# A change to a kernel

A Trainium2 kernel in raw Bass. Each change is traced through the code before it is run; then its result is given, and at the end why.

## The inputs

The reference program's inputs, by name, type and shape:

~~~text
x: float32 [4, 256, 256]
ctx_512: float32 [4, 256, 64]
g_xattn: float32 [1]
g_ffn: float32 [1]
L0_xattn_W_k: float32 [64, 64]
L0_xattn_b_k: float32 [64]
L0_xattn_ln_gamma: float32 [256]
L0_xattn_ln_beta: float32 [256]
L0_ffn_gate_w: float32 [256, 8]
L0_ffn_gate_b: float32 [8]
L0_ffn_w1: float32 [8, 256, 1024]
L0_ffn_b1: float32 [8, 1024]
L0_ffn_w2: float32 [8, 1024, 256]
L0_ffn_b2: float32 [8, 256]
~~~

## The kernel

This version passes the check below. Parts that the changes do not touch are left out, as marked.

~~~python
from contextlib import ExitStack
import numpy as np
import concourse.bass as bass
from concourse import mybir
ALU = mybir.AluOpType
ACT = mybir.ActivationFunctionType
F32 = mybir.dt.float32
F16 = mybir.dt.float16
BF16 = mybir.dt.bfloat16
I32 = mybir.dt.int32
U32 = mybir.dt.uint32
P = 128
X_SCALE = 2.0 ** 10
W_SCALE = 2.0 ** 10
H_SCALE = 2.0 ** 6
LN_EPS = 1e-5
SIM_EPS = 1e-6
def gated_block(nc, x, ctx_kv, g_xattn, g_ffn, w_k, b_k, ln_gamma, ln_beta,
                gate_w, gate_b, w1, b1, w2, b2, out):
    B, S, D = x.shape
    C = ctx_kv.shape[2]
    E, _, F = w1.shape
    N = B * S
    TT = N // P
    HB = S // P
    DC = D // P
# ... lines 27 to 40 stand in the diff
            return es.enter_context(nc.sbuf_tensor(name, shape, dt))
        def sem(name):
            return es.enter_context(nc.semaphore(name))
        bank = [es.enter_context(nc.psum_tensor(f"bank{i}", [P, 512], F32)) for i in range(8)]
        whi = sb("whi", [P, E, 2, CH], F16)
        wlo = sb("wlo", [P, E, 2, CH], F16)
        stage = sb("stage", [P, STG, CH], F32)
# ... lines 48 to 54 stand in the diff
        kv = sb("kv", [P, TT, C], F32)
        pT = sb("pT", [P, DC, S], F32)
        outT = sb("outT", [C, S], F32)
# ... lines 58 to 64 left out
        b1_rows = sb("b1_rows", [E * FC, P], F32)
        b1_sb = sb("b1_sb", [P, E * FC], F32)
        gates = sb("gates", [P, 2], F32)
        gslot = sb("gslot", [P, 1], F32)
        ident = sb("ident", [P, P], F32)
        before = sb("before", [P, P], BF16)
        ones = sb("ones", [P, P], BF16)
# ... lines 72 to 85 left out
        ix = sb("ix", [P, TT, 8], U32)
        ixf = sb("ixf", [P, TT, KTOP], F32)
        iota_e = sb("iota_e", [P, E], F32)
        dif = sb("dif", [P, TT], F32)
        e2 = sb("e2", [P, TT], F32)
        den = sb("den", [P, TT], F32)
        wk2 = sb("wk2", [P, TT, KTOP], F32)
        mask = sb("mask", [P, TT, KTOP, E], F32)
        mcount = sb("mcount", [P, TT, E], BF16)
        wmask = sb("wmask", [P, TT, KTOP, E], F32)
        comb = sb("comb", [P, TT, E], F32)
# ... lines 97 to 107 stand in the diff
        ntf = sb("ntf", [1, E], F32)
        zer8 = sb("zer8", [1, E], F32)
        cend = sb("cend", [1, E], F32)
        cendi = sb("cendi", [1, E], I32)
# ... lines 112 to 116 left out
        col1 = sb("col1", [1, MAXT + 2], F32)
        col2 = sb("col2", [1, MAXT + 2], F32)
        coli = sb("coli", [1, MAXT + 2], I32)
# ... lines 120 to 126 stand in the diff
        hhi = xn[:, 4:6, :].bitcast(F16).rearrange("p a b -> p (a b)").rearrange("p (f t) -> p f t", f=FC)
        hlo = xn[:, 6:8, :].bitcast(F16).rearrange("p a b -> p (a b)").rearrange("p (f t) -> p f t", f=FC)
        xg = ctx_sb[:, 0:4, :].rearrange("p a b -> p (a b)")
        ysb = ctx_sb[:, 4:8, :].rearrange("p a b -> p (a b)")
        x_in = [sem(f"x_in{b}") for b in range(B)]
        ctx_in = sem("ctx_in")
        small_in = sem("small_in")
        pads_out = sem("pads_out")
        w_in = [sem(f"w_in{i}") for i in range(STG)]
        consts = sem("consts")
        wk_t = sem("wk_t")
        wkT_ok = sem("wkT_ok")
        b1_t = sem("b1_t")
        b1_ok = sem("b1_ok")
        ctx_t = sem("ctx_t")
        ctxT_ok = sem("ctxT_ok")
        kv_mm = sem("kv_mm")
        kv_ok = sem("kv_ok")
        kvT_mm = sem("kvT_mm")
        kvT_ok = sem("kvT_ok")
# ... lines 147 to 149 left out
        tanh_ok = sem("tanh_ok")
        dve_step = sem("dve_step")
# ... lines 152 to 154 left out
        p_t = sem("p_t")
# ... lines 156 to 164 left out
        mv3_ok = sem("mv3_ok")
        xn2_ok = sem("xn2_ok")
        rows_out = sem("rows_out")
        x2_t = sem("x2_t")
        x2T_ok = sem("x2T_ok")
        lg_mm = sem("lg_mm")
        dif_ok = sem("dif_ok")
        e2_ok = sem("e2_ok")
# ... lines 173 to 179 stand in the diff
        b2_mm = sem("b2_mm")
        res_ok = sem("res_ok")
        res_out = sem("res_out")
        hi_ok = sem("hi_ok")
# ... lines 184 to 190 stand in the diff
        xhi_ok = sem("xhi_ok")
        xlo_ok = sem("xlo_ok")
        h_mm = sem("h_mm")
# ... lines 194 to 196 left out
        y_mm = sem("y_mm")
        y_ok = sem("y_ok")
        sidx_ok = sem("sidx_ok")
# ... lines 200 to 206 stand in the diff
        EARLY = 4
        def w_dram(n):
# ... lines 209 to 211 left out
        def w_stage(n, lo=0, hi=CH):
            return stage[:, n % STG, lo:hi]
        block = es.enter_context(nc.Block())
        @block.sync
        def _(sp):
            sp.dma_start(xs[:, 0:HB, :], x[0].rearrange("(h p) d -> p h d", p=P)).then_inc(x_in[0], 16)
# ... lines 218 to 220 left out
            sp.dma_start(gw[:, :, :], gate_w.rearrange("(c p) e -> p c e", p=P)).then_inc(gate_in, 16)
            sp.dma_start(gb[:, :], gate_b.partition_broadcast(P)).then_inc(gate_in, 16)
            sp.dma_start(b2_sb[:, :], b2).then_inc(gate_in, 16)
            def load_weights(n):
                if n >= STG:
                    sp.wait_ge(hi_ok, 4 * (n - STG + 1))
                    sp.wait_ge(lo_ok, 4 * (n - STG + 1))
                c = DC if n % 2 == 0 else FC
                sp.dma_start(w_stage(n).rearrange("p (c n) -> p c n", c=c), w_dram(n)).then_inc(w_in[n % STG], 16)
# ... lines 230 to 246 stand in the diff
            act.dma_start(gates[:, 0:1], g_xattn.partition_broadcast(P)).then_inc(small_in, 16)
            act.dma_start(gates[:, 1:2], g_ffn.partition_broadcast(P)).then_inc(small_in, 16)
            act.dma_start(neggamma[:, :], ln_gamma.partition_broadcast(P)).then_inc(small_in, 16)
            act.dma_start(negbeta[:, :], ln_beta.partition_broadcast(P)).then_inc(small_in, 16)
            act.dma_start(b1_rows[:, :], b1.rearrange("e (c p) -> (e c) p", p=P)).then_inc(small_in, 16)
            act.wait_ge(wk_t, 1)
            nc.scalar.copy(wkT[0:C, :], bank[7][0:C, 0:C]).then_inc(wkT_ok, 1)
# ... lines 254 to 264 stand in the diff
                    act.wait_ge(lg_mm, b)
                nc.scalar.copy(x2T[:, :, :].rearrange("p c s -> p (c s)"), bank[3][:, :]).then_inc(x2T_ok, 1)
            def normalise(b):
                act.wait_ge(rstd2_ok, b + 1)
                for h in range(HB):
                    i = HB * b + h
                    nc.scalar.activation(sim[:, b % 2, h, :], bank[4 + h][:, 0:S], ACT.Identity,
                                         bias=nmr[:, i:i + 1], scale=rstd[:, 1, i:i + 1]).then_inc(simn_ok, 1)
            def outT_copy(b):
                act.wait_ge(out_mm, b + 1)
                if b >= 1:
                    act.wait_ge(sim_mm, b)
                nc.scalar.mul(outT[:, :], bank[2][0:C, 0:S], float(D) ** -0.5).then_inc(outT_ok, 1)
# ... lines 278 to 284 left out
            def second_exp(b):
                t = slice(HB * b, HB * b + HB)
                act.wait_ge(dif_ok, b + 1)
                nc.scalar.activation(e2[:, t], dif[:, t], ACT.Exp).then_inc(e2_ok, 1)
            def combT_copy(b):
                act.wait_ge(comb_t, b + 1)
                if b >= 1:
                    act.wait_ge(b2_mm, b)
                nc.scalar.copy(combT[:, :], bank[1][0:E, 0:HB * P]).then_inc(combT_ok, 1)
            def pT_copy(b):
                act.wait_ge(p_t, b + 1)
                if b >= 1:
                    act.wait_ge(out_mm, b)
                nc.scalar.copy(pT[:, :, :].rearrange("p c s -> p (c s)"), bank[0][:, :]).then_inc(pT_ok, 1)
            def high_part(n, q):
                if q == 0:
                    act.wait_ge(w_in[n % STG], 16 * (n // STG + 1))
                r = slice(q * CH // 4, (q + 1) * CH // 4)
                nc.scalar.activation(whi[:, n // 2, n % 2, r], w_stage(n)[:, r], ACT.Copy,
                                     scale=W_SCALE).then_inc(hi_ok, 1)
            def high_half(n):
                for q in range(4):
                    high_part(n, q)
            def store_normed(b):
                act.wait_ge(xn2_ok, HB * (b + 1))
                act.dma_start(xn_rows[b * S:b * S + S, :].rearrange("(h p) d -> p h d", p=P),
                              xn[:, HB * b:HB * b + HB, :]).then_inc(rows_out, 16)
            def store_residual(b):
# ... lines 313 to 350 stand in the diff
            def token_high(n):
                act.wait_ge(xg_t, n)
                nc.scalar.activation(xhi[:, :, :].rearrange("p c t -> p (c t)"), bank[5][:, 0:D], ACT.Copy,
                                     scale=X_SCALE).then_inc(xhi_ok, 1)
            def expert_tile(e, chunk):
                g = act.snap(tile, min_val=0, max_val=MAXT - 1)
                for q in range(FC // 2):
                    act.wait_ge(h_mm, g * 4 + q + 1)
                    for r in range(2):
                        f = 2 * q + r
                        nc.scalar.activation(hact[:, f, :], bank[q][:, r * P:r * P + P], ACT.Gelu_apprx_tanh,
                                             bias=b1_sb[:, e * FC + f:e * FC + f + 1],
                                             scale=1.0 / (X_SCALE * W_SCALE)).then_inc(act_ok, 1)
                token_high(g + 2)
                if chunk is not None:
                    high_half(chunk)
# ... lines 367 to 373 stand in the diff
            tiles_of = [act.value_load(ntile[0:1, e:e + 1], min_val=0, max_val=JT) for e in range(E)]
            for e in range(E):
                tiles_e = tiles_of[e]
                for j in range(PEEL):
                    chunk = 2 * e + EARLY + j if j < 2 and 2 * e + EARLY < NW else None
                    with act.If(tiles_e > j):
                        expert_tile(e, chunk)
                    if chunk is not None:
                        with act.Else():
                            high_half(chunk)
# ... lines 384 to 388 left out
        def _(pool):
            pg = nc.gpsimd
            steps = [0]
            def link(ins):
                steps[0] += 1
                ins.then_inc(pool_step, 1)
                pool.wait_ge(pool_step, steps[0])
            link(pg.memset(ident[:, :], 0.0))
            pg.affine_select(out=ident[:, :], in_=ident[:, :], compare_op=ALU.not_equal, fill=1.0, base=0,
                             pattern=[[-1, P]], channel_multiplier=1).then_inc(ident_ok, 1)
# ... lines 399 to 402 left out
            def normed(k, b):
                link(deviation(k, b))
                for i in range(HB * b, HB * b + HB):
                    ins = pg.tensor_scalar(xn[:, i, :], xs[:, i, :], mneg[:, k, i:i + 1], rstd[:, k, i:i + 1],
                                           ALU.add, ALU.mult)
                    ins.then_inc(xn1_ok if k == 0 else xn2_ok, 1)
            for b in range(B):
                pool.wait_ge(mv1_ok, b + 1)
                normed(0, b)
            link(pg.memset(ones[:, :], 1.0))
            pg.affine_select(out=before[:, :], in_=ones[:, :], compare_op=ALU.is_gt, fill=0.0, base=0,
                             pattern=[[1, P]], channel_multiplier=-1).then_inc(consts, 1)
            pg.memset(zeros[:, :], 0.0).then_inc(consts, 1)
            pg.iota(iota_e[:, :], [[1, E]], base=0, channel_multiplier=0,
# ... lines 417 to 456 stand in the diff
                    out=xg[:, :], out_offset=None, in_=xn_rows,
                    in_offset=bass.IndirectOffsetOnAxis(gidx[:, :].bitcast(U32), 0)).then_inc(xg_in, 16)
                pool.sem_clear(gidx_ok)
            def add_rows(g, first=False):
# ... lines 461 to 470 stand in the diff
                    out=out, out_offset=bass.IndirectOffsetOnAxis(sidx[:, :].bitcast(U32), 0),
                    in_=ysb[:, :], in_offset=None, compute_op=ALU.add).then_inc(added, 16)
                pool.sem_clear(sidx_ok)
# ... lines 474 to 479 stand in the diff
                    gather(g + 2)
                with pool.If(g < total):
# ... lines 482 to 484 left out
        def _(dve):
            v = nc.vector
            steps = [0]
            def link(ins):
                steps[0] += 1
                ins.then_inc(dve_step, 1)
                dve.wait_ge(dve_step, steps[0])
            def mark(ins):
                steps[0] += 1
                ins.then_inc(dve_step, 1)
            v.memset(ctxT[C:C + 1, :], 1.0).then_inc(ones_row, 1)
# ... lines 496 to 498 left out
            def aggregate(k, b, eps, ready):
# ... lines 500 to 505 left out
                v.tensor_scalar(veps[:, k, t], mv[:, k, t, 1], eps, None, ALU.add).then_inc(ready, 1)
# ... lines 507 to 511 left out
            def sim_stats(b):
                for h in range(HB):
                    dve.wait_ge(sim_mm, HB * b + h + 1)
                    mark(v.bn_stats(st[:, 1, HB * b + h, :], bank[4 + h][:, 0:S]))
                aggregate(1, b, SIM_EPS, mv2_ok)
            def affine(b):
# ... lines 518 to 520 left out
                for h in range(HB):
                    i = HB * b + h
                    v.tensor_tensor_reduce(sim[:, b % 2, h, :], sim[:, b % 2, h, :], negbeta[:, :], 1.0, 3.0e38,
                                           ALU.add, ALU.min, negmax[:, i:i + 1]).then_inc(aff_ok, 1)
# ... lines 525 to 537 left out
            def top_two(b):
# ... lines 539 to 549 left out
                link(v.tensor_copy(ixf[:, t, :], ix[:, t, 0:KTOP]))
                link(v.tensor_tensor(mask[:, t, :, :].rearrange("p h k e -> p (h k) e"),
                                     iota_e[:, :].unsqueeze(1).broadcast_to([P, HB * KTOP, E]),
                                     ixf[:, t, :].rearrange("p h k -> p (h k)").unsqueeze(2).broadcast_to(
                                         [P, HB * KTOP, E]), ALU.is_equal))
                v.tensor_tensor(mcount[:, t, :], mask[:, t, 0, :], mask[:, t, 1, :], ALU.add).then_inc(mask_ok, 1)
            def weights(b):
                t = slice(HB * b, HB * b + HB)
                dve.wait_ge(e2_ok, b + 1)
# ... lines 559 to 587 stand in the diff
                v.scalar_tensor_tensor(out=xs[:, t, :].rearrange("p h d -> p (h d)"), in0=bank[1][:, :],
                                       scalar=gates[:, 1:2], in1=xs[:, t, :].rearrange("p h d -> p (h d)"),
                                       op0=ALU.mult, op1=ALU.add).then_inc(res_ok, 1)
            def low_part(n, q):
                if q == 0:
                    dve.wait_ge(w_in[n % STG], 16 * (n // STG + 1))
                r = slice(q * CH // 4, (q + 1) * CH // 4)
                dve.wait_ge(hi_ok, 4 * n + q + 1)
                v.scalar_tensor_tensor(out=wlo[:, n // 2, n % 2, r], in0=w_stage(n)[:, r], scalar=W_SCALE,
                                       in1=whi[:, n // 2, n % 2, r], op0=ALU.mult,
                                       op1=ALU.subtract).then_inc(lo_ok, 1)
            for b in range(B):
                input_stats(b)
# ... lines 601 to 627 stand in the diff
            link(v.tensor_tensor_scan(cend[:, :], ntf[:, :], zer8[:, :], 0.0, ALU.add, ALU.add))
            mark(v.tensor_copy(cendi[:, :], cend[:, :]))
            link(v.tensor_tensor(past[:, :, :], cend[:, :].unsqueeze(1).broadcast_to([1, MAXT + 2, E]),
                                 giota[:, :].unsqueeze(2).broadcast_to([1, MAXT + 2, E]), ALU.is_le))
            mark(v.tensor_tensor(pastn[:, :, :], past[:, :, :], ntf[:, :].unsqueeze(1).broadcast_to([1, MAXT + 2, E]),
                                 ALU.mult))
            link(v.tensor_reduce(eg[:, :], past[:, :, :], mybir.AxisListType.X, ALU.add))
            mark(v.tensor_scalar(egi[:, :], eg[:, :], float(FC), None, ALU.mult))
            link(v.tensor_reduce(sg[:, :], pastn[:, :, :], mybir.AxisListType.X, ALU.add))
            link(v.tensor_tensor(col1[:, :], giota[:, :], sg[:, :], ALU.subtract))
# ... lines 638 to 643 stand in the diff
                                       scalar=X_SCALE, in1=xhi[:, :, :].rearrange("p c t -> p (c t)"),
                                       op0=ALU.mult, op1=ALU.subtract).then_inc(xlo_ok, 1)
            def expert_tile(chunk):
                g = dve.snap(tile, min_val=0, max_val=MAXT - 1)
                for q in range(FC // 2):
                    f = slice(2 * q, 2 * q + 2)
                    dve.wait_ge(act_ok, g * FC + 2 * q + 2)
                    v.tensor_scalar(hhi[:, f, :], hact[:, f, :], H_SCALE, None, ALU.mult).then_inc(hhi_ok, 1)
                    dve.wait_ge(hhi_ok, g * 4 + q + 1)
                    v.scalar_tensor_tensor(out=hlo[:, f, :], in0=hact[:, f, :], scalar=H_SCALE,
                                           in1=hhi[:, f, :], op0=ALU.mult, op1=ALU.subtract).then_inc(hsplit_ok, 1)
                token_low(g + 2)
                if chunk is not None:
# ... lines 657 to 667 stand in the diff
            tiles_of = [dve.value_load(ntile[0:1, e:e + 1], min_val=0, max_val=JT) for e in range(E)]
            for e in range(E):
                tiles_e = tiles_of[e]
                for j in range(PEEL):
                    chunk = 2 * e + EARLY + j if j < 2 and 2 * e + EARLY < NW else None
# ... lines 673 to 683 left out
        def _(pe):
            pe.wait_ge(ident_ok, 1)
            pe.wait_ge(ctx_in, 48)
            pe.transpose(bank[7][0:C, 0:C], wk_sb[:, :], ident[0:C, 0:C]).then_inc(wk_t, 1)
            for i in range(TT):
                t = pe.transpose(bank[i // 4][0:C, i % 4 * P:i % 4 * P + P], ctx_sb[:, i, :], ident[:, :])
                if i % 4 == 3:
                    t.then_inc(ctx_t, 1)
            pe.wait_ge(wkT_ok, 1)
# ... lines 693 to 705 stand in the diff
                if b == 0:
                    pe.wait_ge(ctxT_ok, 1)
                else:
                    pe.wait_ge(pT_ok, b)
                for h in range(HB):
                    for c in range(DC):
                        t = pe.transpose(bank[0][:, c * S + h * P:c * S + h * P + P],
                                         xn[:, HB * b + h, c * P:c * P + P], ident[:, :])
# ... lines 714 to 723 stand in the diff
                                  start=(c == 0), stop=(c == DC - 1))
                m.then_inc(out_mm, 1)
            def similarities(b):
                pe.wait_ge(outT_ok, b + 1)
                pe.wait_ge(kvT_ok, 1 + b // 2)
                if b >= 1:
                    pe.wait_ge(simn_ok, HB * b)
                for h in range(HB):
                    pe.matmul(bank[4 + h][:, 0:S], outT[:, h * P:h * P + P], kvT[:, b * S:b * S + S],
                              start=True, stop=True).then_inc(sim_mm, 1)
            def logits(b):
                pe.wait_ge(xn2_ok, HB * (b + 1))
                if b == 0:
                    pe.wait_ge(kvT_ok, 2)
# ... lines 738 to 740 left out
                for h in range(HB):
                    for c in range(DC):
                        t = pe.transpose(bank[3][:, c * S + h * P:c * S + h * P + P],
                                         xn[:, HB * b + h, c * P:c * P + P], ident[:, :])
# ... lines 745 to 753 stand in the diff
                                      start=(c == 0), stop=(c == DC - 1))
# ... lines 755 to 771 stand in the diff
                if b >= 1:
                    pe.wait_ge(res_ok, b)
                for h in range(HB):
                    t = pe.transpose(bank[1][0:E, h * P:h * P + P], comb[:, HB * b + h, :], ident[:, :])
                t.then_inc(comb_t, 1)
                pe.wait_ge(combT_ok, b + 1)
                for h in range(HB):
# ... lines 779 to 810 stand in the diff
                pe.wait_ge(xg_in, n * 16)
                for c in range(DC):
                    t = pe.transpose(bank[5][:, c * P:c * P + P], xg[:, c * P:c * P + P], ident[:, :])
                t.then_inc(xg_t, 1)
            def expert_tile(e):
                g = pe.snap(tile, min_val=0, max_val=MAXT - 1)
                pe.wait_ge(xlo_ok, g + 1)
                for q in range(FC // 2):
# ... lines 819 to 831 left out
                pe.wait_ge(y_ok, g + 1)
                for f in range(FC):
                    if f % 2 == 0:
                        pe.wait_ge(hsplit_ok, g * 4 + f // 2 + 1)
                    for ht, wt in ((hhi, whi), (hhi, wlo), (hlo, whi)):
                        m = pe.matmul(bank[4][:, 0:D], ht[:, f, :], wt[:, e, 1, f * D:f * D + D],
                                      start=(f == 0 and ht is hhi and wt is whi),
                                      stop=(f == FC - 1 and ht is hlo))
# ... lines 840 to 845 stand in the diff
                pe.wait_ge(hi_ok, 8 * e + 4)
                pe.wait_ge(lo_ok, 8 * e + 4)
# ... lines 848 to 850 left out
                with pe.If(tiles_e > PEEL):
                    with pe.Fori(PEEL, JT) as j:
# ... lines 853 to 856 left out
def kernel(**inputs):
# ... lines 858 to 867 left out
    B, S, D = inputs['x'].shape
# ... lines 869 to 872 left out
~~~

## The check

Each version is built for the chip and then run in the instruction-level simulator with its race detector on. The run must end, and the outputs must be finite and agree with the reference within bounds. A version can fail by a data race, a semaphore race, a deadlock, NaN or inf, wrong values, a read of memory that it has not written, or a refusal by the build. The simulator fills memory that was never written with NaN and refuses most reads of bytes that still belong to an earlier tile.

## Change 1, to the kernel above

~~~diff
--- before.py
+++ after.py
@@ -27,14 +27,12 @@
     FC = F // P
     KTOP = 2
     JT = N // P
-    SLOTS = E * N
     MAXT = (KTOP * N + E * (P - 1)) // P
     PAD = P
     STG = 3
     CH = DC * F
     assert DC * F == FC * D and S == D and HB == 2 and DC == 2 and FC == 8 and E == 8
     xn_rows = nc.dram_tensor("xn_rows", (N + PAD, D), F32).ap()
-    table = nc.dram_tensor("table", (SLOTS, 2), I32).ap()
     es = ExitStack()
     with es:
         def sb(name, shape, dt):
@@ -48,7 +46,10 @@
         xs = sb("xs", [P, TT, D], F32)
         xn = sb("xn", [P, TT, D], F32)
         ctx_sb = sb("ctx_sb", [P, TT, C], F32)
-        ctxT = sb("ctxT", [C + 1, N], F32)
+        shared = sb("shared", [P, N], F32)
+        ctxT = shared[0:C + 1, :]
+        atrow = shared[:, 0:N // 2].rearrange("p (t r) -> p t r", t=HB * KTOP)
+        atcol = shared[:, N // 2:N].rearrange("p (t v c) -> p t v c", t=HB * KTOP, v=2)
         wk_sb = sb("wk_sb", [C, C], F32)
         wkT = sb("wkT", [C + 1, C], F32)
         kvT = sb("kvT", [C, N], F32)
@@ -97,11 +98,16 @@
         combT = sb("combT", [E, HB * P], F32)
         rmask = sb("rmask", [P, TT, KTOP, E], F32)
         ranki = sb("ranki", [P, TT, KTOP], I32)
-        rlow = sb("rlow", [P, TT, KTOP], I32)
-        rrow = sb("rrow", [P, TT, KTOP], I32)
-        slot = sb("slot", [P, TT, KTOP], I32)
-        entry = sb("entry", [P, TT, KTOP, 2], I32)
-        meta = sb("meta", [P, E * JT, 2], I32)
+        rhigh = sb("rhigh", [P, TT, KTOP], I32)
+        rc = sb("rc", [P, TT, KTOP, 2], I32)
+        rcf = sb("rcf", [P, TT, KTOP, 2], F32)
+        tokm = sb("tokm", [P, TT], F32)
+        entw = sb("entw", [P, TT, KTOP], F32)
+        iota_r = sb("iota_r", [P, P], F32)
+        iota_p = sb("iota_p", [P, 1], F32)
+        padid = sb("padid", [P, E * JT], F32)
+        ids = sb("ids", [P, E * JT], I32)
+        wts = sb("wts", [P, E * JT], F32)
         cnti = sb("cnti", [1, E], I32)
         cntr = sb("cntr", [1, E], I32)
         ntile = sb("ntile", [1, E], I32)
@@ -120,7 +126,7 @@
         egi = sb("egi", [1, MAXT + 2], I32)
         gidx = sb("gidx", [P, 1], I32)
         sidx = sb("sidx", [P, 1], I32)
-        wcur = sb("wcur", [P, 1], I32)
+        wcur = sb("wcur", [P, 1], F32)
         xhi = sb("xhi", [P, DC, P], F16)
         xlo = sb("xlo", [P, DC, P], F16)
         hact = xn[:, 0:4, :].rearrange("p a b -> p (a b)").rearrange("p (f t) -> p f t", f=FC)
@@ -173,7 +179,8 @@
         mask_ok = sem("mask_ok")
         rank_mm = sem("rank_mm")
         slot_ok = sem("slot_ok")
-        entry_out = sem("entry_out")
+        place_ok = sem("place_ok")
+        place_mm = sem("place_mm")
         comb_ok = sem("comb_ok")
         comb_t = sem("comb_t")
         combT_ok = sem("combT_ok")
@@ -184,7 +191,7 @@
         lo_ok = sem("lo_ok")
         cnt_mm = sem("cnt_mm")
         plan_ok = sem("plan_ok")
-        meta_in = sem("meta_in")
+        meta_ok = sem("meta_ok")
         gidx_ok = sem("gidx_ok")
         xg_in = sem("xg_in")
         xg_t = sem("xg_t")
@@ -200,7 +207,7 @@
         added = sem("added")
         ysb_free = sem("ysb_free")
         NSMALL = 5
-        NCONST = 7
+        NCONST = 6
         STEPS = B + 2
         NW = 2 * E
         PEEL = 3
@@ -230,17 +237,13 @@
             for n in range(STG):
                 load_weights(n)
             sp.wait_ge(consts, NCONST)
-            sp.dma_start(table.rearrange("(p c) k -> p c k", p=P), meta[:, :, :]).then_inc(pads_out, 16)
             sp.dma_start(xn_rows[N:N + PAD, :], zeros[:, :]).then_inc(pads_out, 16)
             sp.dma_start(out[N:N + PAD, :], zeros[:, :]).then_inc(pads_out, 16)
-            for n in range(STG, EARLY + 2):
-                load_weights(n)
-            sp.wait_ge(entry_out, 16 * TT * KTOP)
-            sp.dma_start(meta[:, :, :], table.rearrange("(p c) k -> p c k", p=P)).then_inc(meta_in, 16)
-            for n in range(EARLY + 2, NW):
+            for n in range(STG, NW):
                 load_weights(n)
         @block.scalar
         def _(act):
+            nc.scalar.preload_act_table(ACT.Exp)
             act.dma_start(ctx_sb[:, :, :], ctx_kv.rearrange("b (h p) c -> p (b h) c", p=P)).then_inc(ctx_in, 16)
             act.dma_start(wk_sb[:, :], w_k).then_inc(ctx_in, 16)
             act.dma_start(wkT[C:C + 1, :], b_k.unsqueeze(0)).then_inc(ctx_in, 16)
@@ -254,11 +257,9 @@
             for i in range(2):
                 act.wait_ge(ctx_t, i + 1)
                 nc.scalar.copy(ctxT[0:C, i * 512:i * 512 + 512], bank[i][0:C, :]).then_inc(ctxT_ok, 1)
-            act.wait_ge(small_in, 16 * NSMALL)
-            nc.scalar.activation(gates[:, :], gates[:, :], ACT.Tanh).then_inc(tanh_ok, 1)
             def kvT_copy(i):
                 act.wait_ge(kvT_mm, i + 1)
-                nc.scalar.copy(kvT[:, i * 512:i * 512 + 512], bank[2 + i][0:C, :]).then_inc(kvT_ok, 1)
+                nc.scalar.copy(kvT[:, i * 512:i * 512 + 512], bank[5 - 2 * i][0:C, :]).then_inc(kvT_ok, 1)
             def x2T_copy(b):
                 act.wait_ge(x2_t, b + 1)
                 if b >= 1:
@@ -313,38 +314,51 @@
                 act.wait_ge(res_ok, b + 1)
                 act.dma_start(out[b * S:b * S + S, :].rearrange("(h p) d -> p h d", p=P),
                               xs[:, HB * b:HB * b + HB, :]).then_inc(res_out, 16)
+            def kv_copy(i):
+                act.wait_ge(kv_mm, i + 1)
+                nc.scalar.copy(kv[:, i * 4:i * 4 + 4, :].rearrange("p t c -> p (t c)"),
+                               bank[4 + 2 * i][:, 0:4 * C]).then_inc(kv_ok, 1)
+            kv_copy(0)
+            pT_copy(0)
             kvT_copy(0)
-            act.wait_ge(kv_mm, 1)
-            nc.scalar.copy(kv[:, :, :].rearrange("p t c -> p (t c)"), bank[4][:, :]).then_inc(kv_ok, 1)
-            pT_copy(0)
+            outT_copy(0)
+            act.wait_ge(small_in, 16 * NSMALL)
+            nc.scalar.activation(gates[:, :], gates[:, :], ACT.Tanh).then_inc(tanh_ok, 1)
+            pT_copy(1)
+            kvT_copy(1)
+            kv_copy(1)
+            act.wait_ge(b1_t, 1)
+            nc.scalar.copy(b1_sb[:, :], bank[7][:, 0:E * FC]).then_inc(b1_ok, 1)
+            high_half(0)
             for s in range(STEPS):
-                if 0 <= s - 1 < B:
-                    normalise(s - 1)
                 if 0 <= s - 2 < B:
                     x2T_copy(s - 2)
                     store_normed(s - 2)
                 if 0 <= s - 1 < B:
                     exponentials(s - 1)
+                if s < B:
+                    normalise(s)
                 if 0 <= s - 2 < B:
                     second_exp(s - 2)
-                if s < B:
-                    outT_copy(s)
                 if s + 1 < B:
-                    pT_copy(s + 1)
+                    outT_copy(s + 1)
+                if s + 2 < B:
+                    pT_copy(s + 2)
                 if s == 0:
-                    kvT_copy(1)
-                    act.wait_ge(b1_t, 1)
-                    nc.scalar.copy(b1_sb[:, :], bank[6][:, 0:E * FC]).then_inc(b1_ok, 1)
-                if s < EARLY:
-                    high_half(s)
-            for b in range(B):
+                    high_half(1)
+                if s == 1:
+                    high_half(2)
+                if s == B:
+                    combT_copy(0)
+                    high_half(3)
+                    store_residual(0)
+            for b in range(1, B):
                 combT_copy(b)
-            for b in range(B):
+            for b in range(1, B):
                 store_residual(b)
             act.wait_ge(b1_ok, 1)
             act.wait_ge(plan_ok, 1)
             act.wait_ge(rows_out, 16 * B)
-            act.wait_ge(meta_in, 16)
             nc.scalar.preload_act_table(ACT.Gelu_apprx_tanh)
             tile = act.alloc_register("act_tile")
             act.reg_mov(tile, 0)
@@ -367,7 +381,7 @@
                 act.wait_ge(y_mm, g + 1)
                 act.wait_ge(ysb_free, g + 1)
                 nc.scalar.activation(ysb[:, :], bank[4][:, 0:D], ACT.Copy,
-                                     scale=wcur[:, :].bitcast(F32)).then_inc(y_ok, 1)
+                                     scale=wcur[:, :]).then_inc(y_ok, 1)
                 act.reg_add(tile, tile, 1)
             act.sem_inc(y_ok, 1)
             token_high(1)
@@ -417,40 +431,58 @@
                     allow_small_or_imprecise_dtypes=True).then_inc(consts, 1)
             pg.iota(giota[:, :], [[1, MAXT + 2]], base=0, channel_multiplier=0,
                     allow_small_or_imprecise_dtypes=True).then_inc(consts, 1)
-            for k in range(KTOP):
-                pg.iota(entry[:, :, k, 0:1], [[P, TT], [1, 1]], base=0, channel_multiplier=1).then_inc(consts, 1)
-            link(pg.memset(meta[:, :, :], 0))
-            pg.iota(meta[:, :, 0:1], [[0, E * JT], [1, 1]], base=N, channel_multiplier=1).then_inc(consts, 1)
+            pg.iota(iota_r[:, :], [[1, P]], base=0, channel_multiplier=0,
+                    allow_small_or_imprecise_dtypes=True).then_inc(consts, 1)
+            pg.iota(iota_p[:, :], [[0, 1]], base=0, channel_multiplier=1,
+                    allow_small_or_imprecise_dtypes=True).then_inc(consts, 1)
+            link(pg.iota(tokm[:, :], [[P, TT]], base=-N, channel_multiplier=1,
+                         allow_small_or_imprecise_dtypes=True))
+            def place(b):
+                pool.wait_ge(slot_ok, b + 1)
+                if b == 0:
+                    pool.wait_ge(kvT_mm, 2)
+                    pool.wait_ge(kv_mm, 2)
+                else:
+                    pool.wait_ge(place_mm, b)
+                for h in range(HB):
+                    i = HB * b + h
+                    for k in range(KTOP):
+                        t = h * KTOP + k
+                        pg.tensor_scalar(atrow[:, t, :], iota_r[:, :], rcf[:, i, k, 0:1], None, ALU.is_equal)
+                        pg.tensor_scalar(atcol[:, t, 0, :], iota_r[:, 0:E * JT], rcf[:, i, k, 1:2],
+                                         tokm[:, i:i + 1], ALU.is_equal, ALU.mult)
+                        pg.tensor_scalar(atcol[:, t, 1, :], iota_r[:, 0:E * JT], rcf[:, i, k, 1:2],
+                                         entw[:, i, k:k + 1], ALU.is_equal, ALU.mult).then_inc(place_ok, 1)
+            def token_weights(b):
+                t = slice(HB * b, HB * b + HB)
+                link(pg.tensor_tensor(wmask[:, t, :, :].rearrange("p h k e -> p (h k) e"),
+                                      mask[:, t, :, :].rearrange("p h k e -> p (h k) e"),
+                                      wk2[:, t, :].rearrange("p h k -> p (h k)").unsqueeze(2).broadcast_to(
+                                          [P, HB * KTOP, E]), ALU.mult))
+                pg.tensor_tensor(comb[:, t, :], wmask[:, t, 0, :], wmask[:, t, 1, :], ALU.add).then_inc(comb_ok, 1)
             for s in range(STEPS):
-                if 0 <= s - 1 < B:
-                    pool.wait_ge(mv3_ok, s)
-                    pool.wait_ge(p_t, s)
-                    normed(2, s - 1)
                 if s < B:
                     t = slice(HB * s, HB * s + HB)
                     pool.wait_ge(mv2_ok, s + 1)
                     link(deviation(1, s))
                     pg.tensor_tensor(nmr[:, t], mneg[:, 1, t], rstd[:, 1, t], ALU.mult).then_inc(rstd2_ok, 1)
+                if 0 <= s - 1 < B:
+                    pool.wait_ge(mv3_ok, s)
+                    pool.wait_ge(p_t, s)
+                    normed(2, s - 1)
                 if 0 <= s - 2 < B:
-                    b = s - 2
-                    pool.wait_ge(slot_ok, b + 1)
-                    if b == 0:
-                        pool.wait_ge(pads_out, 48)
-                    for i in range(HB * b, HB * b + HB):
-                        for k in range(KTOP):
-                            pool.indirect_dma_start(
-                                out=table, out_offset=bass.IndirectOffsetOnAxis(slot[:, i, k:k + 1].bitcast(U32), 0),
-                                in_=entry[:, i, k, :], in_offset=None).then_inc(entry_out, 16)
+                    place(s - 2)
+                    token_weights(s - 2)
+            pool.wait_ge(pads_out, 32)
+            pool.wait_ge(rows_out, 16 * B)
             pool.wait_ge(plan_ok, 1)
-            pool.wait_ge(meta_in, 16)
-            pool.wait_ge(rows_out, 16 * B)
-            pool.wait_ge(res_out, 16 * B)
+            pool.wait_ge(meta_ok, 1)
             total = pool.value_load(cendi[0:1, E - 1:E], min_val=16, max_val=MAXT)
             def gather(g, first=False):
                 col = pool.value_load(coli[0:1, bass.ds(g, 1)], min_val=0, max_val=E * JT - 1)
                 if not first:
                     pool.wait_ge(xg_t, g)
-                pg.tensor_copy(gidx[:, :], meta[:, bass.ds(col, 1), 0:1].rearrange("p a b -> p (a b)")
+                pg.tensor_copy(gidx[:, :], ids[:, bass.ds(col, 1)]
                                ).then_inc(gidx_ok, 1)
                 pool.wait_ge(gidx_ok, 1)
                 pool.indirect_dma_start(
@@ -461,10 +493,10 @@
                 col = pool.value_load(coli[0:1, bass.ds(g, 1)], min_val=0, max_val=E * JT - 1)
                 if not first:
                     pool.wait_ge(added, g * 16)
-                pg.tensor_copy(wcur[:, :], meta[:, bass.ds(col, 1), 1:2].rearrange("p a b -> p (a b)")
+                pg.tensor_copy(wcur[:, :], wts[:, bass.ds(col, 1)]
                                ).then_inc(ysb_free, 1)
                 pool.wait_ge(y_ok, g + 2)
-                pg.tensor_copy(sidx[:, :], meta[:, bass.ds(col, 1), 0:1].rearrange("p a b -> p (a b)")
+                pg.tensor_copy(sidx[:, :], ids[:, bass.ds(col, 1)]
                                ).then_inc(sidx_ok, 1)
                 pool.wait_ge(sidx_ok, 1)
                 pool.indirect_dma_start(
@@ -474,6 +506,7 @@
             gather(0, first=True)
             gather(1)
             gather(2)
+            pool.wait_ge(res_out, 16 * B)
             add_rows(0, first=True)
             with pool.Fori(1, MAXT) as g:
                 with pool.If(g + 1 < total):
@@ -559,29 +592,21 @@
                 link(v.tensor_scalar(den[:, t], e2[:, t], 1.0, None, ALU.add))
                 link(v.reciprocal(wk2[:, t, 0], den[:, t]))
                 link(v.tensor_tensor(wk2[:, t, 1], e2[:, t], wk2[:, t, 0], ALU.mult))
-                mark(v.tensor_scalar(entry[:, t, :, 1].bitcast(F32), wk2[:, t, :], gslot[:, 0:1], None, ALU.mult))
-            def token_weights(b):
-                t = slice(HB * b, HB * b + HB)
-                link(v.tensor_tensor(wmask[:, t, :, :].rearrange("p h k e -> p (h k) e"),
-                                     mask[:, t, :, :].rearrange("p h k e -> p (h k) e"),
-                                     wk2[:, t, :].rearrange("p h k -> p (h k)").unsqueeze(2).broadcast_to(
-                                         [P, HB * KTOP, E]), ALU.mult))
-                v.tensor_tensor(comb[:, t, :], wmask[:, t, 0, :], wmask[:, t, 1, :], ALU.add).then_inc(comb_ok, 1)
+                mark(v.tensor_scalar(entw[:, t, :], wk2[:, t, :], gslot[:, 0:1], None, ALU.mult))
             def slots(b):
                 t = slice(HB * b, HB * b + HB)
                 dve.wait_ge(rank_mm, b + 1)
                 link(v.tensor_tensor(rmask[:, t, :, :],
-                                     bank[7][:, 0:HB * E].rearrange("p (h e) -> p h e", h=HB).unsqueeze(2).broadcast_to(
+                                     bank[6][:, 32:32 + HB * E].rearrange("p (h e) -> p h e", h=HB).unsqueeze(2).broadcast_to(
                                          [P, HB, KTOP, E]),
                                      mask[:, t, :, :], ALU.mult))
                 with nc.allow_low_precision(reason="whole numbers below 1024"):
                     link(v.tensor_reduce(ranki[:, t, :], rmask[:, t, :, :], mybir.AxisListType.X, ALU.add))
-                link(v.tensor_scalar(rlow[:, t, :], ranki[:, t, :], P - 1, 6, ALU.bitwise_and, ALU.logical_shift_left))
-                link(v.scalar_tensor_tensor(out=rrow[:, t, :], in0=ranki[:, t, :], scalar=7, in1=rlow[:, t, :],
-                                            op0=ALU.logical_shift_right, op1=ALU.bitwise_or))
-                v.scalar_tensor_tensor(out=slot[:, t, :], in0=ix[:, t, 0:KTOP].bitcast(I32), scalar=3,
-                                       in1=rrow[:, t, :], op0=ALU.logical_shift_left,
-                                       op1=ALU.bitwise_or).then_inc(slot_ok, 1)
+                mark(v.tensor_scalar(rc[:, t, :, 0], ranki[:, t, :], P - 1, None, ALU.bitwise_and))
+                link(v.tensor_scalar(rhigh[:, t, :], ranki[:, t, :], 7, None, ALU.logical_shift_right))
+                link(v.scalar_tensor_tensor(out=rc[:, t, :, 1], in0=ix[:, t, 0:KTOP].bitcast(I32), scalar=3,
+                                            in1=rhigh[:, t, :], op0=ALU.logical_shift_left, op1=ALU.bitwise_or))
+                v.tensor_copy(rcf[:, t, :, :], rc[:, t, :, :]).then_inc(slot_ok, 1)
             def bias_out(b):
                 t = slice(HB * b, HB * b + HB)
                 dve.wait_ge(b2_mm, b + 1)
@@ -601,27 +626,32 @@
             dve.wait_ge(small_in, 16 * NSMALL)
             mark(v.tensor_scalar(neggamma[:, :], neggamma[:, :], -1.0, None, ALU.mult))
             mark(v.tensor_scalar(negbeta[:, :], negbeta[:, :], -1.0, None, ALU.mult))
-            dve.wait_ge(tanh_ok, 1)
-            mark(v.tensor_scalar(gslot[:, :], gates[:, 1:2], 1.0 / (H_SCALE * W_SCALE), None, ALU.mult))
+            def low_half(n):
+                for q in range(4):
+                    low_part(n, q)
             for s in range(STEPS):
                 if 0 <= s - 1 < B:
                     affine(s - 1)
+                if s < B:
+                    sim_stats(s)
+                if s == 0:
+                    dve.wait_ge(tanh_ok, 1)
+                    mark(v.tensor_scalar(gslot[:, :], gates[:, 1:2], 1.0 / (H_SCALE * W_SCALE), None, ALU.mult))
+                    low_half(0)
+                if s == STEPS - 1:
+                    bias_out(0)
+                    low_half(2)
                 if 0 <= s - 2 < B:
                     top_two(s - 2)
                 if 0 <= s - 1 < B:
                     residual(s - 1)
+                if s == STEPS - 2:
+                    low_half(1)
                 if 0 <= s - 2 < B:
                     weights(s - 2)
                     slots(s - 2)
-                if s < B:
-                    sim_stats(s)
-                if s >= STEPS - EARLY + 1:
-                    for q in range(4):
-                        low_part(s - (STEPS - EARLY + 1), q)
-            for b in range(B):
-                token_weights(b)
             dve.wait_ge(cnt_mm, 1)
-            link(v.tensor_copy(cnti[:, :], bank[7][0:1, 64:64 + E]))
+            link(v.tensor_copy(cnti[:, :], bank[6][0:1, 64:64 + E]))
             link(v.tensor_scalar(cntr[:, :], cnti[:, :], P - 1, None, ALU.add))
             link(v.tensor_scalar(ntile[:, :], cntr[:, :], 7, None, ALU.logical_shift_right))
             link(v.tensor_copy(ntf[:, :], ntile[:, :]))
@@ -638,6 +668,11 @@
             link(v.scalar_tensor_tensor(out=col2[:, :], in0=eg[:, :], scalar=float(JT), in1=col1[:, :],
                                         op0=ALU.mult, op1=ALU.add))
             v.tensor_scalar(coli[:, :], col2[:, :], float(E * JT - 1), None, ALU.min).then_inc(plan_ok, 1)
+            dve.wait_ge(place_mm, B)
+            link(v.tensor_scalar(padid[:, :], bank[7][:, 0:E * JT], 0.0, iota_p[:, 0:1], ALU.is_equal, ALU.mult))
+            v.tensor_copy(wts[:, :], bank[7][:, E * JT:2 * E * JT])
+            v.scalar_tensor_tensor(out=ids[:, :], in0=bank[7][:, 0:E * JT], scalar=float(N), in1=padid[:, :],
+                                   op0=ALU.add, op1=ALU.add).then_inc(meta_ok, 1)
             def token_low(n):
                 dve.wait_ge(xhi_ok, n)
                 v.scalar_tensor_tensor(out=xlo[:, :, :].rearrange("p c t -> p (c t)"), in0=bank[5][:, 0:D],
@@ -657,11 +692,9 @@
                     for q in range(4):
                         low_part(chunk, q)
                 dve.reg_add(tile, tile, 1)
-            for b in range(B):
+            for b in range(1, B):
                 bias_out(b)
-            for q in range(4):
-                low_part(EARLY - 1, q)
-            dve.wait_ge(plan_ok, 1)
+            low_half(EARLY - 1)
             tile = dve.alloc_register("dve_tile")
             dve.reg_mov(tile, 0)
             token_low(1)
@@ -693,13 +726,13 @@
             pe.wait_ge(ones_row, 1)
             def keys(i):
                 pe.wait_ge(ctxT_ok, i + 1)
-                pe.matmul(bank[2 + i][0:C, :], wkT[:, :], ctxT[:, i * 512:i * 512 + 512],
+                pe.matmul(bank[5 - 2 * i][0:C, :], wkT[:, :], ctxT[:, i * 512:i * 512 + 512],
                           start=True, stop=True).then_inc(kvT_mm, 1)
-            def values():
-                pe.wait_ge(ctxT_ok, 2)
-                for i in range(TT):
-                    m = pe.matmul(bank[4][:, i * C:i * C + C], ctxT[:, i * P:i * P + P], wkT[:, :],
-                                  start=True, stop=True)
+            def values(i):
+                pe.wait_ge(ctxT_ok, i + 1)
+                for t in range(4):
+                    m = pe.matmul(bank[4 + 2 * i][:, t * C:t * C + C], ctxT[:, (4 * i + t) * P:(4 * i + t + 1) * P],
+                                  wkT[:, :], start=True, stop=True)
                 m.then_inc(kv_mm, 1)
             def transpose_p(b):
                 pe.wait_ge(xn1_ok, HB * (b + 1))
@@ -714,10 +747,8 @@
                 t.then_inc(p_t, 1)
             def attend(b):
                 pe.wait_ge(pT_ok, b + 1)
-                if b == 0:
-                    pe.wait_ge(kv_ok, 1)
-                    pe.wait_ge(kvT_ok, 1)
-                else:
+                pe.wait_ge(kv_ok, 1 + b // 2)
+                if b >= 1:
                     pe.wait_ge(outT_ok, b)
                 for c in range(DC):
                     m = pe.matmul(bank[2][0:C, 0:S], kv[:, HB * b + c, :], pT[:, c, :],
@@ -745,9 +776,9 @@
                 t.then_inc(x2_t, 1)
                 pe.wait_ge(x2T_ok, b + 1)
                 if b == 0:
-                    pe.wait_ge(b1_ok, 1)
+                    pe.wait_ge(kv_ok, 2)
                 else:
-                    pe.wait_ge(mask_ok, b)
+                    pe.wait_ge(slot_ok, b)
                 for h in range(HB):
                     for c in range(DC):
                         m = pe.matmul(bank[6][:, h * E:h * E + E], x2T[:, c, h * P:h * P + P], gw[:, c, :],
@@ -755,17 +786,23 @@
                 m.then_inc(lg_mm, 1)
             def ranks(b):
                 pe.wait_ge(mask_ok, b + 1)
-                if b >= 1:
-                    pe.wait_ge(slot_ok, b)
-                else:
+                if b == 0:
                     pe.wait_ge(consts, NCONST)
                 for h in range(HB):
                     i = HB * b + h
-                    o = bank[7][:, h * E:h * E + E]
+                    o = bank[6][:, 32 + h * E:32 + h * E + E]
                     m = pe.matmul(o, before[:, :], mcount[:, i, :], start=True, stop=(i == 0))
                     for k in range(i):
                         m = pe.matmul(o, ones[:, :], mcount[:, k, :], start=False, stop=(k == i - 1))
                 m.then_inc(rank_mm, 1)
+            def place(b):
+                pe.wait_ge(place_ok, HB * KTOP * (b + 1))
+                if b == 0:
+                    pe.wait_ge(b1_ok, 1)
+                for t in range(HB * KTOP):
+                    m = pe.matmul(bank[7][:, 0:2 * E * JT], atrow[:, t, :], atcol[:, t, :, :],
+                                  start=(b == 0 and t == 0), stop=(b == B - 1 and t == HB * KTOP - 1))
+                m.then_inc(place_mm, 1)
             def bias_rows(b):
                 pe.wait_ge(comb_ok, b + 1)
                 pe.wait_ge(ctxT_ok, 2)
@@ -779,32 +816,40 @@
                     m = pe.matmul(bank[1][:, h * D:h * D + D], combT[:, h * P:h * P + P], b2_sb[:, :],
                                   start=True, stop=True)
                 m.then_inc(b2_mm, 1)
+            values(0)
+            transpose_p(0)
             keys(0)
-            values()
-            transpose_p(0)
+            attend(0)
+            keys(1)
+            similarities(0)
+            transpose_p(1)
+            values(1)
+            pe.wait_ge(small_in, 16 * NSMALL)
+            pe.transpose(bank[7][:, 0:E * FC], b1_rows[:, :], ident[0:E * FC, 0:E * FC]).then_inc(b1_t, 1)
+            attend(1)
             for s in range(STEPS):
                 if 0 <= s - 2 < B:
                     logits(s - 2)
-                if s < B:
-                    attend(s)
-                if s == 0:
-                    keys(1)
-                    pe.wait_ge(small_in, 16 * NSMALL)
-                    pe.transpose(bank[6][:, 0:E * FC], b1_rows[:, :], ident[0:E * FC, 0:E * FC]).then_inc(b1_t, 1)
-                if s < B:
-                    similarities(s)
+                if 0 <= s - 3 < B:
+                    place(s - 3)
+                if s == STEPS - 1:
+                    bias_rows(1)
                 if 0 <= s - 2 < B:
                     ranks(s - 2)
+                if s == B:
+                    bias_rows(0)
                 if s + 1 < B:
-                    transpose_p(s + 1)
-            pe.wait_ge(slot_ok, B)
+                    similarities(s + 1)
+                if s + 2 < B:
+                    transpose_p(s + 2)
+                    attend(s + 2)
             for k in range(TT):
-                m = pe.matmul(bank[7][:, 64:64 + E], ones[:, :], mcount[:, k, :], start=(k == 0), stop=(k == TT - 1))
+                m = pe.matmul(bank[6][:, 64:64 + E], ones[:, :], mcount[:, k, :], start=(k == 0), stop=(k == TT - 1))
             m.then_inc(cnt_mm, 1)
-            for b in range(B):
+            place(B - 1)
+            for b in range(2, B):
                 bias_rows(b)
             pe.wait_ge(plan_ok, 1)
-            pe.wait_ge(res_ok, B)
             tile = pe.alloc_register("pe_tile")
             pe.reg_mov(tile, 0)
             def transpose_tokens(n):
@@ -840,6 +885,7 @@
                 m.then_inc(y_mm, 1)
                 pe.reg_add(tile, tile, 1)
             transpose_tokens(1)
+            pe.wait_ge(res_ok, B)
             tiles_of = [pe.value_load(ntile[0:1, e:e + 1], min_val=0, max_val=JT) for e in range(E)]
             for e in range(E):
                 tiles_e = tiles_of[e]
~~~

### Trace

1. Sizes from the code: B=4, S=D=256, N=1024, TT=8, C=64 (the old `kv` copy filled 512 = 8·C columns), E=JT=8, STEPS=6. The hunks, in order:
- DRAM `table` is removed.
- `ctxT`, `atrow` and `atcol` become views of `shared` [128,1024].
- New `rhigh`, `rc`, `rcf`, `tokm`, `entw`, `iota_r`, `iota_p`, `padid`, `ids`, `wts`; `wcur` becomes F32.
- `place_ok`, `place_mm`, `meta_ok` replace `entry_out`, `meta_in`; NCONST 7→6.
- SP drops the table DMAs.
- ACT: Exp preload, tanh moved, keys read from banks 5/3, values from banks 4/6, `b1` from bank 7, loop reordered.
- Pool: new iotas, `place`, `token_weights`, `pads_out` 32, `res_out` wait moved.
- DVE: ranks read at `bank[6][:, 32:48]`, counts at `bank[6][0:1, 64:72]`, `ids`/`wts` from bank 7, `plan_ok` wait dropped.
- PE: the same bank moves, new `place`, `pe.wait_ge(slot_ok, B)` removed, `res_ok` wait moved.

2. Counts. `consts` is incremented by `before`, `zeros`, `iota_e`, `giota`, `iota_r` and `iota_p`: 6 = NCONST. `pads_out` gets two DMAs, 32. `high_half` runs 0, 1, 2, 3 and `low_half` 0 (s=0), 1 (s=4), 2 (s=5), 3 (after the loop), so `4 * n + q + 1` still counts in order. Load 3 needs `hi_ok` 4 and `lo_ok` 4, both reached by s=0.

3. Aliasing in `shared`. `atrow` is 4×128 = 512 columns and `atcol` 4×2×64 = 512. Can Pool overwrite `ctxT` while PE still reads it? `place(0)` waits `kvT_mm` 2 and `kv_mm` 2, which are posted by `keys(1)` and `values(1)`, the last readers. Pool `place(b)` for b=1..3 waits `place_mm` b before rewriting. PE `place(b)` waits `place_ok` 4, 8, 12, 16. That increment sits on the third Pool instruction of each triple; all three write each partition from the core that owns it, and the Trainium skill ("TensorE: Matmul & The Clock Gate") gives GPSIMD a strict FIFO per Q7 core. `iota_r` reaches Pool through `consts` → `ranks(0)` → `rank_mm` → `slot_ok`. `tokm` is linked. All Pool operands are in SBUF.

4. Start-up banks. `values(0)` writes bank 4, and `kv_copy(0)` reads it; `attend(0)` waits `kv_ok` 1 before `similarities(0)` rewrites it. `keys(0)` writes bank 5; `similarities(0)` waits `kvT_ok` 1. `keys(1)` writes bank 3; `logits(0)` waits `kvT_ok` 2. `values(1)` writes bank 6; `logits(0)` waits `kv_ok` 2. The `b1` transpose into bank 7 follows `wkT_ok` 1, and PE `place(0)` waits `b1_ok` 1. `attend(2)` reads `kv` tiles 4 and 5 behind `kv_ok` 1 + 2//2 = 2. Every reuse has its wait.

5. Is `outT_copy(1)` safe with only `sim_mm` 1, when `similarities(0)` posts two? It runs on ACT after `normalise(0)`, which waits `rstd2_ok` 1, and that follows `sim_stats(0)` waiting `sim_mm` 2. At s=1 and s=2, `normalise(s)` precedes `outT_copy(s + 1)` in the same way. The bodies of `exponentials` and `residual` are left out, so their use of `sim` is not traced.

6. Is there a wait cycle? At s=2, `similarities(3)` needs `simn_ok` 6 from `normalise(2)`, which needs `sim_stats(2)` and so `sim_mm` 6, posted by PE at s=1. At s=3, Pool `place(1)` needs `place_mm` 1; PE posts it after `logits(1)`, which needs `xn2_ok` 4 (Pool s=2) and `slot_ok` 1. At s=4, `store_residual(0)` needs `res_ok` 1 from `bias_out(0)` at DVE s=5, which needs only PE s=4. At s=5, `bias_rows(1)` needs `combT_ok` 2; ACT reaches `combT_copy(1)` after `second_exp(3)`, fed by `top_two(3)`, fed by `logits(3)`, which PE has already issued. The printed waits form no cycle.

7. Values in bank 7. `tokm` holds token − 1024, from −1024 to −1, never 0. An empty slot reads 0 and gets `ids` = 1024 + p, a pad row; a filled slot gets the token number. One group of 16 matmuls has `start` only at b=0, t=0, and no other matmul writes bank 7 meanwhile. DVE reads it after `place_mm` 4, with one PSUM input per instruction. Column `ix<<3 | rank>>7` matches `coli` = expert·8 + tile.

8. Bank 6 inside the loop now holds logits (0:16) and ranks (32:48). `logits(b)` waits `slot_ok` b, so `top_two(b-1)` and `slots(b-1)` have read. `ranks(b)` waits `mask_ok` b+1, the end of `top_two(b)`, whose bank read is in left-out lines above linked instructions. `slots(b)` waits `rank_mm` b+1. Between `ranks(b)` and `logits(b+1)` PE writes banks 0, 1, 2, 4 and 5, so b=0, 1 and 2 are ordered.

9. The last trip. At s=5 PE issues `ranks(3)`; the conditions `s == B`, `s + 1 < B` and `s + 2 < B` are all false, so the next PE instructions are the eight count matmuls:
`m = pe.matmul(bank[6][:, 64:64 + E], ones[:, :], mcount[:, k, :], ...)`.
The line `pe.wait_ge(slot_ok, B)` that stood before them is removed. The last PE wait on that semaphore is `slot_ok` 3 in `logits(3)`. DVE `slots(3)` waits `rank_mm` 4 and reads `bank[6][:, 32:48]` on all 128 partitions. Does anything order that read against the count writes? `dve.wait_ge(cnt_mm, 1)` comes after `slots(3)`, so it does not hold the read back. PE's waits at s=5, among them `place_ok` 12, `comb_ok` 2, `res_ok` 1, `combT_ok` 2 and `mask_ok` 4, are all met before `slots(3)` runs. `place_ok` 16, which would imply `slot_ok` 4, is waited only in `place(B - 1)`, after the counts. The two accesses are unordered.

10. Do disjoint columns excuse it? The Trainium skill ("PSUM — Partial Sum Buffer") states that a TensorE write and a VectorE read in one bank and quadrant collide even at different columns. Both accesses span all four quadrants. The timing also lines them up: `combT_ok` 2 follows `second_exp(3)`, so DVE can finish `weights(3)` and stand at `rank_mm` 4 before `ranks(3)` ends, then read as the count matmuls start. This is a bank conflict on bank 6.

11. Remaining moved waits. DVE's load of `ntile` follows a linked write and `token_low(1)`, whose `xhi_ok` comes from ACT after `plan_ok`. `transpose_tokens(1)` writes bank 5 only; `res_ok` 4 still precedes the expert matmuls into bank 1. The gathers read `xn_rows` after `pads_out` 32 and `rows_out` 64, and `add_rows(0)` follows `res_out` 64. SBUF growth is small: `shared` takes the 4 KiB per partition that `ctxT` took. Whether Pool accepts `is_equal` with pointer scalars, the Trainium skill does not say.

12. Weighing. The start-up banks, the aliasing, the counts and the slot values close on printed lines, and no cycle appears. One fault holds on every schedule as a missing order: the count matmuls into bank 6 against the read in `slots(3)`. A refusal of a new Pool operand would come earlier but has no support in the printed lines. The forecast is a data race, reported as a PSUM bank conflict on bank 6 at the end of the last batch.

Verdict before the run: it fails with a data race (chance of passing: 17 in 100).

### Result

The version failed with a data race.

~~~text
PsumBankConflict: PSUM bank conflict (core 0): DVE READ(bank6) and the earlier PE WRITE(bank6) both use PSUM bank 6, partitions 0-31, and nothing orders them: the earlier instruction is PE instruction #148 and engine DVE is only synchronized with PE instructions through #140.
Prior Instruction I-4556 :  PE Matmult out=[dt.float32@bank6_set+64:[[512, 128], [1, 8]]] in=[dt.bfloat16@mcount_set+56:[[64, 128], [1, 8]], dt.bfloat16@ones_set:[[128, 128], [1, 128]]] start_tensor_calc=False stop_tensor_calc=True tile_size=(128, 128) tile_position=(0, 0)  update:S[cnt_mm]++1
Current Instruction I-2398 : DVE TensorTensor wait:S[rank_mm]>=4 out=[dt.float32@rmask_set+96:[[128, 128], [1, 32]]] in=[dt.float32@bank6_set+32:[[512, 128], [8, 2], [0, 2], [1, 8]], dt.float32@mask_set+96:[[128, 128], [1, 32]]] op=AluOpType.mult  update:S[dve_step]++1
~~~

## Trying a fix

Step 9 found this. PE #148 (`mcount_set+56`, `update:S[cnt_mm]++1`) is the eighth count matmul; the DVE read of `bank6_set+32`, held only by `rank_mm` >= 4, is `slots(3)`. DVE's knowledge ends at #140, before those eight. The removed `pe.wait_ge(slot_ok, B)` must return before them.

~~~diff
--- before.py
+++ after.py
@@ -844,4 +844,5 @@
                     transpose_p(s + 2)
                     attend(s + 2)
+            pe.wait_ge(slot_ok, B)
             for k in range(TT):
                 m = pe.matmul(bank[6][:, 64:64 + E], ones[:, :], mcount[:, k, :], start=(k == 0), stop=(k == TT - 1))
~~~

`slot_ok` 4 is posted after the multiply that reads bank 6, so the counts follow that read. DVE reaches it through `rank_mm` 4, already issued by PE, and through `b2_mm` 1 and `e2_ok` 4, neither of which needs the counts, so no cycle appears. Nothing is allocated or recounted. The main risk is a second fault in the final placement, the `ids` and `wts` reads or the expert loop, which the stopped run may not have reached. Chance of passing: 84 in 100.

The patched version passed the check.

The run confirms that the restored wait orders the pair and that no second fault or deadlock follows; the patched version was not run on a chip. The patch cures the fault. `slot_ok` comes at the end of `slots(3)`, later than its bank 6 read, so the overlap of the counts with the arithmetic after that read is given up. The rest of the change stays.

## Why change 1 failed

The deciding rule comes from the Trainium skill ("PSUM — Partial Sum Buffer"): a TensorE write and a VectorE read in one bank and quadrant collide even at disjoint columns. Before the change, ranks and counts also shared a bank (bank 7), and `pe.wait_ge(slot_ok, B)` protected the read. On a chip an overlap in time would raise `PSUM_COLLISION` and could give `slots(3)` wrong ranks, by the same page; not run.

The trace in hindsight. Steps 9 and 10 decided it. Step 8 is false in one list: `transpose_p` and `attend` last run at s=1, so after `ranks(b)` for b=0, 1 and 2 PE writes neither bank 0 nor bank 2. It writes banks 4 and 5 (`similarities(3)`, b=0), nothing (b=1) and bank 1 (`bias_rows(0)`, b=2) before `logits(b+1)`. The conclusion of the step stands, since none of these is bank 6. Steps 5, 6 and 8 rested partly on left-out bodies (`exponentials`, `residual`, `top_two`); step 6 used `top_two` without saying that part of it is left out. The timing in step 10 was a guess that the verdict did not need, since the message objects to the missing order. The doubt of steps 11 and 12 about Pool `is_equal` with pointer scalars is settled for the build and the simulator: the patched version keeps those lines and passes. On a chip it is not run.

To carry over. When a change removes a TensorE wait or moves matmul outputs into a PSUM bank that another engine reads, trace the last loop trip and the first instructions after the loop. Each write needs a semaphore order against each access of that bank and quadrant by another engine, whatever the columns.
